# A change to a kernel

A Trainium2 kernel in raw Bass. Each change is traced through the code before it is run; then its result is given, and at the end why.

## The inputs

From the reference program:

~~~python
kernel_name = 'mk_conv_seq_d2_conv_nchw256_r2_d65dff'
~~~

The reference program's inputs, by name, type and shape:

~~~text
x: float32 [16, 128, 32, 32]
L0_conv_gn_scale: float32 [128]
L0_conv_gn_bias: float32 [128]
L0_conv_Wq: float32 [128, 128]
L0_conv_bq: float32 [128]
L0_conv_Wk: float32 [128, 128]
L0_conv_bk: float32 [128]
L0_conv_Wv: float32 [128, 128]
L0_conv_bv: float32 [128]
L0_conv_Wp: float32 [128, 128]
L0_conv_bp: float32 [128]
L1_conv_gn_w: float32 [128]
L1_conv_gn_b: float32 [128]
L1_conv_qkv_w: float32 [384, 128]
L1_conv_qkv_b: float32 [384]
L1_conv_proj_w: float32 [128, 128]
L1_conv_proj_b: float32 [128]
~~~

## The kernel

This version passes the check below. Parts that the changes do not touch are left out, as marked.

~~~python
from contextlib import ExitStack
import math
import concourse.bass as bass
from concourse import mybir
F32 = mybir.dt.float32
F32R = mybir.dt.float32r
ALU = mybir.AluOpType
ACT = mybir.ActivationFunctionType
AX = mybir.AxisListType
C = 128
N = 1024
HALF = 512
KT = N // C
HEADS = 4
DH = C // HEADS
SPLIT = 3 * DH
STEPS = 2 * KT
NVEC = 12
RING = 4
SCALE = 1.0 / math.sqrt(C)
EPS = (1e-6, 1e-5)
WQ, WK, WV, WP = range(4)
GAMMA, BETA, BQ, BK, BV, BP = range(6)
GAPS = 4 * STEPS
MAXES = 2 * KT * HEADS
FIRST = MAXES // 2
def folded(pieces):
    out = []
    for name, arg, offset, *at in pieces:
        for back in range(4):
            here = [g - GAPS * back if g is not None and g // GAPS == back else None for g in at]
            if any(g is not None for g in here):
                out.append((name, arg, offset - back, *here))
    return out
TILE_GAPS, TILE_FIRST = 8, 41
def tile_pieces(t, first):
    return [("score1", (t, 0), 0, first, None, None),
            ("score1", (t, 1), 0, first + 1, None, None),
            ("max1", t, 0, None, None, first + 1),
            ("exp1", t, 0, None, first + 1, None),
            ("rinv", t, 0, None, None, first + 3),
            ("turn", t, 0, first + 3, first + 3, None),
            ("pv1a", t, 0, first + 5, first + 6, None),
            ("pv1b", t, 0, first + 6, None, None)]
BLOCK1 = [(p[0], p[1], -1) + p[3:] for t in range(KT) for p in tile_pieces(t, TILE_FIRST + TILE_GAPS * t)] + [
    ("out", 0, -1, GAPS + 13, None, GAPS + 13), ("out", 1, -1, GAPS + 42, None, GAPS + 43),
]
VALUES = [("pv", n, 0, 8 * n + 11, None, None) for n in range(STEPS // 2)]
MAX_EARLY = (
    19, 25, 27, 27, 28, 35, 36, 36, 38, 43, 44, 47, 51, 53, 53, 57, 59, 60, 64, 65, 66, 67, 67, 68, 69, 71, 76, 77,
    78, 81, 82, 83, 86, 87,
)
MAX_LATE = (
    19, 24, 25, 28, 29, 30, 31, 31, 33, 34, 41, 44, 45, 47, 48, 50, 51, 54, 55, 59, 60, 62, 62, 67, 68, 69, 73, 73,
    74, 79,
)
MAX_AT = sorted([(g, 0) for g in MAX_EARLY] + [(g, 1) for g in MAX_LATE])
EARLY_MAX = [("max", n, 1, g, None, g) for n, (g, late) in enumerate(MAX_AT) if not late]
LATE_MAX = [("max", n, 1, g, None, g) for n, (g, late) in enumerate(MAX_AT) if late]
SHIFTS = [
    ("gather", 0, 1, None, None, 55), ("shift", 0, 1, 58, None, 58), ("gather", 1, 1, None, None, GAPS + 24),
    ("shift", 1, 1, GAPS + 28, None, GAPS + 28),
]
NEXT0 = [
    ("stats0", 0, 2, None, None, 40), ("mean0", 0, 2, 46, None, 46), ("var0", 0, 2, 49, None, 49),
    ("affine0", 0, 2, None, None, 61), ("norm0", 0, 2, None, GAPS + 1, None),
    ("q0", 0, 2, GAPS + 5, GAPS + 5, GAPS + 5), ("q0", 1, 2, GAPS + 5, GAPS + 5, GAPS + 5),
    ("k0", 0, 2, GAPS + 6, GAPS + 6, GAPS + 8), ("k0", 1, 2, GAPS + 7, GAPS + 7, GAPS + 8),
    ("v0", 0, 2, GAPS + 11, GAPS + 11, None), ("v0", 1, 2, GAPS + 20, GAPS + 20, None),
]
CHAIN = [
    ("save", 0, 0, None, 34, None), ("sums", 0, 0, 45, 45, None), ("recip", (0, 0), 0, None, None, 49),
    ("recip", (0, 1), 0, None, None, 52), ("recip", (0, 2), 0, None, None, 54), ("recip", (0, 3), 0, None, None, 57),
    ("proj", 0, 0, 61, None, 61), ("stats1", 0, 0, None, None, 62), ("save", 1, 0, None, GAPS + 2, None),
    ("sums", 1, 0, GAPS + 7, GAPS + 7, None), ("recip", (1, 0), 0, None, None, GAPS + 10),
    ("recip", (1, 1), 0, None, None, GAPS + 11), ("recip", (1, 2), 0, None, None, GAPS + 15),
    ("recip", (1, 3), 0, None, None, GAPS + 15), ("proj", 1, 0, GAPS + 19, None, GAPS + 19),
    ("stats1", 1, 0, None, None, GAPS + 20), ("mean1", 0, 0, GAPS + 22, None, GAPS + 22),
    ("var1", 0, 0, GAPS + 23, None, GAPS + 24), ("affine1", 0, 0, None, None, GAPS + 27),
    ("norm1", 0, 0, None, GAPS + 31, None), ("q1", 0, 0, GAPS + 36, GAPS + 36, GAPS + 37),
    ("q1", 1, 0, GAPS + 36, GAPS + 36, GAPS + 37), ("k1", 0, 0, GAPS + 38, GAPS + 38, GAPS + 39),
    ("k1", 1, 0, GAPS + 38, GAPS + 38, GAPS + 39), ("v1", 0, 0, GAPS + 40, GAPS + 40, None),
    ("v1", 1, 0, GAPS + 41, GAPS + 41, None),
]
ROUND = folded(EARLY_MAX + BLOCK1 + VALUES + CHAIN + NEXT0 + SHIFTS + LATE_MAX)
ADD_THEN = {
    2: (("scale", 1, -1),), 4: (("form", 0, 0),), 6: (("rstd", 1, -1),), 20: (("rstd", 0, 2), ("scale", 0, 0),),
}
HEAD = [
    ("norm0", 0, 0, None, 0, None), ("stats0", 0, 1, None, None, 0),
    ("q0", 0, 0, 1, 1, 1), ("k0", 0, 0, 2, 2, 2), ("mean0", 0, 1, 3, None, 3), ("k0", 1, 0, 4, 4, 4),
    ("q0", 1, 0, 5, 5, 5), ("var0", 0, 1, 6, None, 6),
] + [("max", n, 0, 10 + n, None, 10 + n) for n in range(FIRST)] + [
    ("v0", 0, 0, 18, 18, None), ("v0", 1, 0, 19, 19, None), ("affine0", 0, 1, None, None, 20),
    ("gather", 0, 0, None, None, 10 + FIRST), ("shift", 0, 0, 11 + FIRST, None, 11 + FIRST)]
HEAD_GAPS = 12 + FIRST
FIRST_MAX = [*range(4), *(g for g in range(10, 24) for _ in range(2))]
ROUND_FIRST = [p for p in ROUND if (p[0] not in ("max", "gather", "shift") or p[2]) and p[:3] != ("pv", 0, 0)] + [
    ("pv", 0, 0, 8, None, None)] + [
    ("max", FIRST + n, 0, g, None, g) for n, g in enumerate(FIRST_MAX)] + [
    ("gather", 1, 0, None, None, 24), ("shift", 1, 0, 25, None, 25)]
END_AT = {(KT - 5 + n, -2): g for n, g in enumerate((1, 9, 18, 27, 36))}
END_AT.update({(0, -1): 46, (1, -1): 55})
def end_tile_pieces(t, offset, first):
    return [("score1", (t, 0), offset, first, None, None), ("score1", (t, 1), offset, first + 1, None, None),
            ("max1", t, offset, None, None, first + 1), ("exp1", t, offset, None, first + 1, None),
            ("rinv", t, offset, None, None, first + 3), ("turn", t, offset, first + 4, first + 4, None),
            ("pv1a", t, offset, first + 7, first + 8, None), ("pv1b", t, offset, first + 8, None, None)]
TILE_PIECES = ("score1", "max1", "exp1", "rinv", "turn", "pv1a", "pv1b")
END_PIECES = [("out", 1, -2, 45, None, 45), ("pv", 0, 0, 8, None, None)] + [
    (name, arg, -1, g, g, g) for name, arg, g in (("q1", 0, 38), ("q1", 1, 38), ("k1", 0, 40), ("k1", 1, 40))] + [
    ("v1", 0, -1, 45, 45, None), ("v1", 1, -1, 45, 45, None)]
ROUND_END = [p for p in ROUND if p[0] not in TILE_PIECES and p[:3] not in [q[:3] for q in END_PIECES]] + [
    p for (t, offset), first in END_AT.items() for p in end_tile_pieces(t, offset, first)] + END_PIECES
DIRECT = 2
LAST_TILE, LAST_FIRST, LAST_SPACE = 2, 3, 4
def last_tile_pieces(t, offset, first):
    return [("score1", (t, 0), offset, first, None, None), ("score1", (t, 1), offset, first, None, None),
            ("max1", t, offset, None, None, first), ("exp1", t, offset, None, first + 1, None),
            ("rinv", t, offset, None, None, first + 2), ("turn", t, offset, first + 5, first + 5, None),
            ("pv1a", t, offset, first + 10, first + 10, None), ("pv1b", t, offset, first + 10, None, None)]
def tile_of(piece):
    return piece[1][0] if piece[0] == "score1" else piece[1]
LAST_TILES = [(t, -2) for t in range(LAST_TILE, KT)] + [(t, -1) for t in range(KT)]
LAST_AT = {tile: LAST_FIRST + LAST_SPACE * n for n, tile in enumerate(LAST_TILES)}
LAST_BLOCK1 = [p for tile in LAST_TILES for p in last_tile_pieces(*tile, LAST_AT[tile])]
LAST_CHAIN = [
    ("save", 1, -1, None, 4, None), ("sums", 1, -1, 4, 4, None), ("recip", (1, 0), -1, None, None, 5),
    ("recip", (1, 1), -1, None, None, 5), ("recip", (1, 2), -1, None, None, 8), ("recip", (1, 3), -1, None, None, 8),
    ("proj", 1, -1, 14, None, 14), ("stats1", 1, -1, None, None, 14),
    ("mean1", 0, -1, 16, None, 15), ("var1", 0, -1, 17, None, 16), ("affine1", 0, -1, None, None, 17),
    ("norm1", 0, -1, None, 18, None),
    ("q1", 0, -1, 22, 22, 22), ("q1", 1, -1, 22, 22, 22), ("k1", 0, -1, 24, 24, 24), ("k1", 1, -1, 24, 24, 24),
    ("v1", 0, -1, 34, 34, None), ("v1", 1, -1, 34, 34, None),
]
ROUND_LAST = [p for p in folded(VALUES) if p[2] == -1] + LAST_CHAIN + LAST_BLOCK1 + [
    ("out", 0, -2, LAST_AT[3, -2] + 11, None, LAST_AT[3, -2] + 11),
    ("out", 1, -2, LAST_AT[KT - 1, -2] + 11, None, LAST_AT[KT - 1, -2] + 11),
    ("out", 0, -1, LAST_AT[3, -1] + 11, None, LAST_AT[3, -1] + 11),
    ("out", 1, -1, LAST_AT[KT - 1, -1] + 11, None, LAST_AT[KT - 1, -1] + 11),
]
LAST_GAPS = LAST_AT[KT - 1, -1] + 12
PE, SC, VE = 3, 4, 5
BANKED = {"max": VE, "q0": VE, "k0": VE, "q1": VE, "k1": VE, "v0": SC, "v1": SC, "mean0": VE, "var0": VE, "mean1": VE,
          "var1": VE, "shift": VE, "sums": SC, "proj": VE, "out": VE}
IN_ACC = ("q0", "k0", "q1", "k1")
def rounds_of(images):
    return [("head", 0, HEAD_GAPS)] + [("round", i, GAPS if i < images else LAST_GAPS) for i in range(images + 1)]
def pieces_of(kind, i, engine, gap, images):
    table = (HEAD if kind == "head" else ROUND_FIRST if i == 0 else ROUND_END if i == images - 1
             else ROUND_LAST if i == images else ROUND)
    return [(p[0], p[1], i + p[2]) for p in table if p[engine] == gap and 0 <= i + p[2] < images]
def all_pieces(engine, images):
    out, before = [], 0
    for kind, i, gaps in rounds_of(images):
        out += [(piece, before + gap) for gap in range(gaps) for piece in pieces_of(kind, i, engine, gap, images)]
        before += gaps
    return out
def in_head(piece):
    return head_maximum(piece) or (piece[2] == 0 and piece[0] in ("q0", "k0", "v0"))
def head_maximum(piece):
    return piece[0] == "max" and piece[2] == 0 and piece[1] < FIRST
BANKS = 5
FIRST_PIECES = [(("mean0", 0, 0), -1), (("var0", 0, 0), -1)]
def bank_uses(images):
    back = {VE: dict(all_pieces(VE, images)), SC: dict(all_pieces(SC, images))}
    uses, counts, last, free = {}, [[0, 0] for _ in range(BANKS)], [None] * BANKS, [(-1, 0)] * BANKS
    for piece, _ in FIRST_PIECES + all_pieces(PE, images):
        if piece[0] in BANKED:
            shared = (0, 1, 3, 4) if in_head(piece) else (0, 1)
            in_acc = piece[0] in IN_ACC and piece[1] == 0 and piece != ("k0", 0, 0)
            b = 2 if in_acc else min(shared, key=lambda n: free[n])
            uses[piece] = (b, sum(counts[b]), counts[b][0], counts[b][1], last[b])
            last[b] = BANKED[piece[0]]
            free[b] = (back[last[b]].get(piece, -1), len(uses))
            counts[b][0 if last[b] == VE else 1] += 1
    return uses
def bass_two_attention_blocks(nc, x, weights, vectors, constants, out):
    images = x.shape[0]
    x_dram = x.rearrange("b c h w -> b c (h w)")
    out_dram = out.rearrange("b c h w -> b c (h w)")
    uses = bank_uses(images)
    TWO_SETS = KT * (images - 2) + LAST_TILE
    def bank_of(piece):
        return uses[piece][0]
    def filled(piece):
        return uses[piece][1] + 1
    def given_back(piece):
        return uses[piece][2 if BANKED[piece[0]] == VE else 3] + 1
    def tile_set(j, t):
        return (t - LAST_TILE) % 2 if KT * j + t >= TWO_SETS else 0
    def tiles_before(j, t):
        T = KT * j + t
        return T if T <= TWO_SETS else T - 1
    def block_of(i, half, kt):
        return i * 2 * (KT - 1) + half * (KT - 1) + kt - 1
    def ring_slot(i, half, kt):
        return block_of(i, half, kt) % RING
    with ExitStack() as ctx:
        def sb(name, shape, dt=F32):
            return ctx.enter_context(nc.sbuf_tensor(name, shape, dt))
        def ps(name, shape, dt=F32):
            return ctx.enter_context(nc.psum_tensor(name, shape, dt))
        def sem(name):
            return ctx.enter_context(nc.semaphore(name))
        wts = sb("wts", [C, 8, C])
        vecs = sb("vecs", [C, NVEC])
        consts = sb("consts", [C, 3, C])
        wq_scaled = sb("wq_scaled", [C, 2, C])
        bq_scaled = sb("bq_scaled", [C, 2])
        wp_scaled = sb("wp_scaled", [C, C])
        wv_turned = sb("wv_turned", [C, C])
        wv_proj = sb("wv_proj", [C, C])
        proj_bias = sb("proj_bias", [C, 2])
        ones = sb("ones", [C, DH])
        minus_half = sb("minus_half", [C, 1])
        xin = sb("xin", [C, N])
        x1 = sb("x1", [C, 3, N])
        xh = sb("xh", [C, N])
        part = [sb(n, [C, N], F32R) for n in ("q_hi", "q_lo", "k_hi", "k_lo")]
        part1 = [sb(n, [C, N], F32R) for n in ("q1_hi", "q1_lo", "k1_hi", "k1_lo")]
        qs = sb("q_stack", [C, 3, HEADS, HALF], F32R)
        ks = sb("k_stack", [C, 2, HEADS, N], F32R)
        v0 = sb("v0", [C, 2, KT, C])
        v1 = sb("v1", [C, KT, C])
        probs = sb("probs", [C, RING, HEADS, HALF])
        sum0 = sb("sum0", [C, 2, HEADS, HALF])
        probs1 = sb("probs1", [C, N])
        turned = sb("turned", [C, N])
        mixed1 = sb("mixed1", [C, KT, C])
        mix = sb("mix", [C, N])
        rb = sb("rb", [C, N])
        halfmax = sb("halfmax", [C, HEADS, KT, 2])
        rowmax = sb("rowmax", [C, 2, HEADS * KT // 2])
        neg = sb("neg", [HEADS * KT // 2, C], F32R)
        negmax = sb("negmax", [C, KT])
        rowsum = sb("rowsum", [C, KT])
        rowinv = sb("rowinv", [C, KT])
        stats = [sb(f"stats{b}", [C, 2, 6]) for b in range(2)]
        mv = [sb(f"mv{b}", [C, 2]) for b in range(2)]
        gn = [sb(f"gn{b}", [C, 7]) for b in range(2)]
        DIFF, NEGMEAN, VARIN, VAREPS, RSTD, GAIN, OFFSET = range(7)
        parts_dram = nc.dram_tensor("parts_dram", (4, C, N), F32).ap()
        scores = ps("scores", [C, 3, HALF])
        acc = ps("acc", [C, HALF])
        scores1 = ps("scores1", [C, N])
        banks = [ps(f"bank{b}", [C, HALF]) for b in range(2)] + [acc, scores1[:, 0:HALF], scores1[:, HALF:N]]
# ... lines 248 to 257 left out
        GN_STEPS = 5
# ... lines 259 to 265 left out
        STACK_DMAS = 3
# ... lines 267 to 272 left out
        ADDS = 2 * (KT - 1)
# ... lines 274 to 285 left out
        PREP_PE, PREP_VE = 4, 9
        def w(b, which):
            return wts[:, 4 * b + which, :]
        def vec(b, which):
            return vecs[:, 6 * b + which:6 * b + which + 1]
        identity = consts[:, 0, :]
        def max_of(n):
            return n // FIRST * 4 + n // 4 % 4, n // 16 % 2, n % 4
        def halves(h):
            return slice(HALF * h, HALF * (h + 1))
        def tile(t):
            return slice(C * t, C * (t + 1))
        def head(h):
            return slice(DH * h, DH * (h + 1))
        def score_bank(i, index):
            return scores[:, (4 * STEPS * i + index) % 3, :]
        def q_half(i, half):
            return (2 * i + half) % 3
        def score1_pair(j, t):
            return scores[:, 0:2, :].rearrange("p b n -> p (b n)") if tile_set(j, t) else scores1[:, :]
        def out1(j, t):
            return scores[:, 2, 0:C] if KT * j + t >= TWO_SETS else scores1[:, 0:C]
        def probs1_of(j, t):
            return probs[:, 0, 0:2, :].rearrange("p h n -> p (h n)") if tile_set(j, t) else probs1[:, :]
        def turned_of(j, t):
            return probs[:, 0, 2:4, :].rearrange("p h n -> p (h n)") if tile_set(j, t) else turned[:, :]
        def hi_count(b, which, half, i):
            order = ((0, 0), (1, 0), (1, 1), (0, 1)) if (b, i) == (0, 0) else ((0, 0), (0, 1), (1, 0), (1, 1))
            return 4 * i + order.index((which, half)) + 1
        def has0(i):
            return 0 <= i < images
        block = ctx.enter_context(nc.Block())
        @block.sync
        def _(sp):
# ... lines 320 to 322 left out
            def load_x(i):
                sp.wait_ge(norm_done[0], i)
                sp.dma_start(xin[:, :], x_dram[i]).then_inc(xin_loaded, 16)
            def put_parts(i):
                for n, which in enumerate(("q0", "k0")):
                    sp.wait_ge(hi_done[0], max(hi_count(0, n, half, i) for half in range(2)))
                    sp.dma_start(parts_dram[2 * n], part[2 * n][:, :].bitcast(F32)).then_inc(parts_out[n], 16)
                    for piece in [(which, h, i) for h in range(2)]:
                        sp.wait_ge(bank_free[bank_of(piece)][VE], given_back(piece))
                    sp.dma_start(parts_dram[2 * n + 1], part[2 * n + 1][:, :].bitcast(F32)).then_inc(parts_out[n], 16)
            def stack_queries(i, half):
                sp.wait_ge(parts_out[0], 32 * (i + 1))
                if 2 * i + half >= 3:
                    sp.wait_ge(score_full, 4 * KT * (2 * i + half - 2) + (half == 0))
                for group, k in enumerate((0, 1, 0)):
                    sp.dma_start(qs[DH * group:DH * (group + 1), q_half(i, half), :, :].bitcast(F32),
                                 parts_dram[k][:, halves(half)].rearrange("(h r) n -> r h n", h=HEADS)).then_inc(
                                     stacked_q[half], 16)
            def stack_keys(i, half):
                sp.wait_ge(parts_out[1], 32 * (i + 1))
                for group, k in enumerate((2, 2, 3)):
                    sp.dma_start(ks[DH * group:DH * (group + 1), i % 2, :, halves(half)].bitcast(F32),
                                 parts_dram[k][:, halves(half)].rearrange("(h r) n -> r h n", h=HEADS)).then_inc(
                                     stacked_k[half], 16)
            def load_shift(i, half):
                piece = ("shift", half, i)
                sp.wait_ge(bank_free[bank_of(piece)][VE], given_back(piece))
                sp.dma_start(qs[SPLIT:SPLIT + 1, q_half(i, half), :, :].rearrange(
                    "p h (t n) -> p (h t) n", n=C).bitcast(F32), neg[:, :].bitcast(F32)).then_inc(shift_loaded, 16)
            def store(i, half):
                piece = ("out", half, i)
                sp.wait_ge(bank_free[bank_of(piece)][VE], given_back(piece))
                sp.dma_start(out_dram[i][:, halves(half)], x1[:, i % 3, halves(half)]).then_inc(stored, 16)
# ... lines 356 to 364 left out
            for i in range(images):
                if has0(i + 2):
                    load_x(i + 2)
                if has0(i + 1):
                    put_parts(i + 1)
                    stack_queries(i + 1, 0)
# ... lines 371 to 374 left out
                load_shift(i, 1)
                if has0(i + 1):
                    stack_queries(i + 1, 1)
                if i >= 2:
                    store(i - 2, 1)
                if i >= 2 and has0(i + 1):
                    sp.wait_ge(stored, 32 * (i - 1))
                    sp.dma_start(x1[:, (i + 1) % 3, :], x_dram[i + 1]).then_inc(x1_loaded, 16)
                if has0(i + 1):
                    load_shift(i + 1, 0)
            for i in range(images - 2, images):
# ... lines 386 to 389 left out
        def _(pool):
# ... lines 391 to 394 left out
            def rstd(b, i):
                piece = (f"var{b}", 0, i)
                pool.wait_ge(bank_free[bank_of(piece)][VE], given_back(piece))
                pool.tensor_tensor(gn[b][:, RSTD:RSTD + 1], gn[b][:, VAREPS:VAREPS + 1], minus_half[:, :],
                                   ALU.pow).then_inc(rstd_done[b], 1)
            def form_x1(i):
                pool.wait_ge(x1_loaded, 16 * max(i + 1, 3))
                pool.tensor_scalar(x1[:, i % 3, :], x1[:, i % 3, :], math.sqrt(0.5), proj_bias[:, 0:1], ALU.mult,
                                   ALU.add).then_inc(x1_formed, 1)
            def scale(half, i):
                pool.wait_ge(recip_done, 4 * (2 * i + half + 1))
                pool.wait_ge(saved, 2 * i + half + 1)
                pool.tensor_tensor(mix[:, halves(half)], mix[:, halves(half)], rb[:, halves(half)],
                                   ALU.mult).then_inc(scaled, 1)
            def add(i, half, kt, two):
                pool.wait_ge(exp_done, 4 * (STEPS * i + KT * half + kt) + 2 * two + 2)
                total = sum0[:, half, 2 * two:2 * two + 2, :]
                if kt == 1:
                    pool.wait_ge(pv_done, STEPS * i + KT * half + 1)
                else:
                    pool.wait_ge(added[two], block_of(i, half, kt))
                pool.tensor_tensor(total, total, probs[:, ring_slot(i, half, kt), 2 * two:2 * two + 2, :],
                                   ALU.add).then_inc(added[two], 1)
# ... lines 418 to 423 left out
            for i in range(images):
                for n in range(2 * ADDS - (2 * DIRECT if i == images - 1 else 0)):
                    half, kt, two = n // ADDS, n // 2 % (KT - 1) + 1, n % 2
                    add(i, half, kt, two)
                    for piece, arg, offset in ADD_THEN.get(n, ()):
                        if has0(i + offset):
                            if piece == "form":
                                form_x1(i + offset)
                            elif piece == "scale":
                                scale(arg, i + offset)
                            else:
                                rstd(arg, i + offset)
            scale(1, images - 1)
            rstd(1, images - 1)
        @block.scalar
        def _(act):
            def exp(i, index):
                n, h = divmod(index, 4)
                half, kt = divmod(n, KT)
                if h == 0 and kt == 0:
                    if i:
                        piece = ("sums", half, i - 1)
                        act.wait_ge(bank_full[bank_of(piece)], filled(piece))
                elif h == 0 and block_of(i, half, kt) >= RING:
                    before = block_of(i, half, kt) - RING
                    bi, rest = divmod(before, 2 * (KT - 1))
# ... lines 450 to 455 left out
            def save(i, half):
                act.wait_ge(pv_done, STEPS * i + KT * (half + 1))
                if i:
                    piece = ("proj", half, i - 1)
                    act.wait_ge(bank_full[bank_of(piece)], filled(piece))
                act.copy(mix[:, halves(half)], acc[:, :]).then_inc(saved, 1)
            def exp1(j, t):
                act.wait_ge(negmax_done, KT * j + t + 1)
                if KT * j + t:
                    act.wait_ge(turned_full, tiles_before(j, t))
                act.activation(probs1_of(j, t), score1_pair(j, t), ACT.Exp, bias=negmax[:, t:t + 1],
                               accum_out=rowsum[:, t:t + 1]).then_inc(exp1_done, 1)
            def evict(j, t):
                act.wait_ge(turned_full, KT * j + t + 1)
                if KT * j + t:
                    act.wait_ge(pv1_done, tiles_before(j, t))
                act.copy(turned_of(j, t), score1_pair(j, t)).then_inc(evicted, 1)
            def oevict(j, t):
                act.wait_ge(pv1_done, KT * j + t + 1)
                act.wait_ge(rinv_done, KT * j + t + 1)
                if j:
                    before = ("out", t // 4, j - 1)
                    act.wait_ge(bank_full[bank_of(before)], filled(before))
                act.activation(mixed1[:, t, :], out1(j, t), ACT.Identity,
                               scale=rowinv[:, t:t + 1]).then_inc(oevicted, 1)
            def norm(b, i):
                act.wait_ge(affine_done[b], i + 1)
                if b == 0 and i == 1:
                    act.wait_ge(xin_loaded, 16 * (i + 1))
                before = ("v1", 1, i - 3) if b == 0 else ("v0", 1, min(i + 2, images - 1))
                if before[2] >= 0:
                    act.wait_ge(bank_full[bank_of(before)], filled(before))
# ... lines 488 to 493 left out
            def high(b, which, half, i):
                piece = ("qk"[which] + str(b), half, i)
                p = bank_of(piece)
                act.wait_ge(bank_full[p], filled(piece))
                if (which, half) == (0, 0) and i and b == 0:
                    if i == 1:
                        act.wait_ge(rowmax_done, 1)
                    for stacked in (*stacked_q, *stacked_k):
                        act.wait_ge(stacked, 16 * STACK_DMAS * i)
                elif (which, half) == (0, 0) and i:
                    act.wait_ge(score1_full, 2 * KT * i)
                bias = bq_scaled[:, b:b + 1] if which == 0 else vec(b, BK)
                act.activation((part, part1)[b][2 * which][:, halves(half)], banks[p][:, :], ACT.Identity,
                               bias=bias).then_inc(hi_done[b], 1)
            def value(b, half, i):
                piece = (f"v{b}", half, i)
                p = bank_of(piece)
                act.wait_ge(bank_full[p], filled(piece))
                if b == 0 and half == 0 and i >= 2:
                    act.wait_ge(pv_done, STEPS * (i - 1))
                if b == 1 and half == 0 and i:
                    act.wait_ge(pv1_done, KT * i)
                dst = v0[:, i % 2, :, :] if b == 0 else v1[:, :, :]
                act.copy(dst[:, 4 * half:4 * half + 4, :].rearrange("p t n -> p (t n)"),
                         banks[p][:, :]).then_inc(bank_free[p][SC], 1)
            def row_sums(i, half):
                piece = ("sums", half, i)
                p = bank_of(piece)
                act.wait_ge(bank_full[p], filled(piece))
                if i:
                    act.wait_ge(scaled, 2 * i + half - 1)
                act.copy(rb[:, halves(half)], banks[p][:, :]).then_inc(bank_free[p][SC], 1)
# ... lines 526 to 530 left out
            for kind, i, gaps in rounds_of(images):
                for gap in range(gaps):
                    if kind == "round" and has0(i):
                        exp(i, gap)
                    for name, arg, img in pieces_of(kind, i, SC, gap, images):
                        if name == "turn":
                            evict(img, arg)
                        elif name == "pv1a":
                            oevict(img, arg)
                        elif name == "exp1":
                            exp1(img, arg)
                        elif name == "save":
                            save(img, arg)
                        elif name in ("norm0", "norm1"):
                            norm(int(name[-1]), img)
                        elif name in ("q0", "q1", "k0", "k1"):
                            high(int(name[-1]), "qk".index(name[0]), arg, img)
                        elif name in ("v0", "v1"):
                            value(int(name[-1]), arg, img)
                        elif name == "sums":
                            row_sums(img, arg)
        @block.vector
        def _(dve):
            def col(b, n):
                return gn[b][:, n:n + 1]
# ... lines 556 to 566 left out
            def group_mean(b, i):
                piece = (f"mean{b}", 0, i)
                p = bank_of(piece)
                dve.wait_ge(bank_full[p], filled(piece))
                dve.tensor_tensor(col(b, DIFF), mv[b][:, 0:1], banks[p][:, 0:1], ALU.subtract)
                dve.tensor_scalar(col(b, NEGMEAN), banks[p][:, 0:1], -1.0, None,
                                  ALU.mult).then_inc(bank_free[p][VE], 1)
                dve.wait_ge(bank_free[p][VE], given_back(piece))
                dve.tensor_scalar(col(b, VARIN), col(b, DIFF), col(b, DIFF), mv[b][:, 1:2], ALU.mult,
                                  ALU.add).then_inc(gn_step[b], 1)
            def group_var(b, i):
                piece = (f"var{b}", 0, i)
                p = bank_of(piece)
                dve.wait_ge(bank_full[p], filled(piece))
                dve.tensor_scalar(col(b, VAREPS), banks[p][:, 0:1], EPS[b], None,
                                  ALU.add).then_inc(bank_free[p][VE], 1)
            def affine(b, i):
                dve.wait_ge(rstd_done[b], i + 1)
                dve.tensor_scalar(col(b, GAIN), col(b, RSTD), vec(b, GAMMA), None, ALU.mult).then_inc(gn_step[b], 1)
                dve.wait_ge(gn_step[b], GN_STEPS * (i + 1))
                dve.tensor_scalar(col(b, OFFSET), col(b, NEGMEAN), col(b, GAIN), vec(b, BETA), ALU.mult,
                                  ALU.add).then_inc(affine_done[b], 1)
            def low(b, which, half, i):
                piece = ("qk"[which] + str(b), half, i)
                p = bank_of(piece)
                hi, lo = (part, part1)[b][2 * which:2 * which + 2]
                dve.wait_ge(hi_done[b], hi_count(b, which, half, i))
                bias = bq_scaled[:, b:b + 1] if which == 0 else vec(b, BK)
                dve.scalar_tensor_tensor(out=lo[:, halves(half)], in0=banks[p][:, :], scalar=bias,
                                         in1=hi[:, halves(half)].bitcast(F32), op0=ALU.add,
                                         op1=ALU.subtract).then_inc(bank_free[p][VE], 1)
            def maximum(n, i):
                piece = ("max", n, i)
                p = bank_of(piece)
                t, half, h = max_of(n)
                dve.wait_ge(bank_full[p], filled(piece))
                dve.tensor_reduce(halfmax[:, h, t, half:half + 1], banks[p][:, :], AX.X,
                                  ALU.max).then_inc(bank_free[p][VE], 1)
            def gather(half, i):
                for n in range(2):
                    piece = ("max", FIRST * (half + 1) - 1 - n, i)
                    dve.wait_ge(bank_free[bank_of(piece)][VE], given_back(piece))
                tiles = slice(KT // 2 * half, KT // 2 * (half + 1))
                dve.tensor_reduce(rowmax[:, half, :].rearrange("p (h t) -> p h t", h=HEADS),
                                  halfmax[:, :, tiles, :], AX.X, ALU.max).then_inc(rowmax_done, 1)
            def shift(half, i):
                piece = ("shift", half, i)
                p = bank_of(piece)
                dve.wait_ge(bank_full[p], filled(piece))
                if 2 * i + half:
                    dve.wait_ge(shift_loaded, 16 * (2 * i + half))
                dve.tensor_scalar(neg[:, :], banks[p][0:HEADS * KT // 2, 0:C], -1.0, None,
                                  ALU.mult).then_inc(bank_free[p][VE], 1)
            def recip(half, quarter, i):
                if quarter == 0:
                    piece = ("sums", half, i)
                    dve.wait_ge(bank_free[bank_of(piece)][SC], given_back(piece))
                cut = rb[:, HALF * half + C * quarter:HALF * half + C * (quarter + 1)]
                dve.reciprocal(cut, cut).then_inc(recip_done, 1)
            def residual(half, i):
                piece = ("proj", half, i)
                p = bank_of(piece)
                dve.wait_ge(bank_full[p], filled(piece))
                dve.wait_ge(x1_formed, i + 1)
                res = x1[:, i % 3, halves(half)]
                dve.tensor_tensor(res, banks[p][:, :], res, ALU.add).then_inc(bank_free[p][VE], 1)
            def max1(j, t):
                dve.wait_ge(score1_full, 2 * (KT * j + t + 1))
                dve.tensor_reduce(negmax[:, t:t + 1], score1_pair(j, t), AX.X, ALU.max,
                                  negate=True).then_inc(negmax_done, 1)
            def rinv(j, t):
                dve.wait_ge(exp1_done, KT * j + t + 1)
                dve.reciprocal(rowinv[:, t:t + 1], rowsum[:, t:t + 1]).then_inc(rinv_done, 1)
            def output(half, j):
                piece = ("out", half, j)
                p = bank_of(piece)
                dve.wait_ge(bank_full[p], filled(piece))
                res = x1[:, j % 3, halves(half)]
                dve.scalar_tensor_tensor(out=res, in0=banks[p][:, :], scalar=proj_bias[:, 1:2], in1=res,
                                         op0=ALU.add, op1=ALU.add).then_inc(bank_free[p][VE], 1)
            half_stats(0, 0, 0)
            half_stats(0, 1, 0)
            dve.wait_ge(const_loaded, 48)
            group_mean(0, 0)
            for b in range(2):
                dve.tensor_scalar(wq_scaled[:, b, :], w(b, WQ), SCALE, None, ALU.mult).then_inc(prep_ve, 1)
                dve.tensor_scalar(bq_scaled[:, b:b + 1], vec(b, BQ), SCALE, None, ALU.mult).then_inc(prep_ve, 1)
            group_var(0, 0)
            dve.tensor_scalar(wp_scaled[:, :], w(0, WP), math.sqrt(0.5), None, ALU.mult).then_inc(prep_ve, 1)
            dve.wait_ge(prep_pe, 3)
            dve.tensor_copy(wv_turned[:, :], scores1[:, 0:C]).then_inc(prep_ve, 1)
            dve.tensor_scalar(proj_bias[:, 0:1], acc[:, 0:1], vec(0, BP), math.sqrt(0.5), ALU.add,
                              ALU.mult).then_inc(prep_ve, 1)
            dve.tensor_scalar(proj_bias[:, 1:2], scores[:, 0, 0:1], vec(1, BP), None, ALU.add).then_inc(prep_ve, 1)
            affine(0, 0)
            dve.wait_ge(prep_pe, 4)
            dve.tensor_copy(wv_proj[:, :], scores1[:, HALF:HALF + C]).then_inc(prep_ve, 1)
            for kind, i, gaps in rounds_of(images):
                for gap in range(gaps):
                    for name, arg, img in pieces_of(kind, i, VE, gap, images):
                        if name == "max":
                            maximum(arg, img)
                        elif name == "stats0":
                            half_stats(0, 0, img)
                            half_stats(0, 1, img)
                        elif name == "stats1":
                            half_stats(1, arg, img)
                        elif name in ("mean0", "mean1"):
                            group_mean(int(name[-1]), img)
                        elif name in ("var0", "var1"):
                            group_var(int(name[-1]), img)
                        elif name in ("affine0", "affine1"):
                            affine(int(name[-1]), img)
                        elif name in ("q0", "q1", "k0", "k1"):
                            low(int(name[-1]), "qk".index(name[0]), arg, img)
                        elif name == "gather":
                            gather(arg, img)
                        elif name == "shift":
                            shift(arg, img)
                        elif name == "recip":
                            recip(*arg, img)
                        elif name == "proj":
                            residual(arg, img)
                        elif name == "max1":
                            max1(img, arg)
                        elif name == "rinv":
                            rinv(img, arg)
                        elif name == "out":
                            output(arg, img)
        @block.tensor
        def _(pe):
            def score(i, index):
                n, h = divmod(index, 4)
                half, kt = divmod(n, KT)
                if i == 0 and index == 0:
                    pe.wait_ge(prep_pool, 3)
                if kt == 0 and h == 0:
                    pe.wait_ge(shift_loaded, 16 * (2 * i + half + 1))
                    pe.wait_ge(stacked_q[half], 16 * STACK_DMAS * (i + 1))
                    for keys in range(2):
                        pe.wait_ge(stacked_k[keys], 16 * STACK_DMAS * (i + 1))
                if 4 * STEPS * i + index >= 3:
                    pe.wait_ge(exp_done, 4 * STEPS * i + index - 2)
                pe.matmul(score_bank(i, index), ks[0:SPLIT + 1, i % 2, h, tile(kt)],
                          qs[0:SPLIT + 1, q_half(i, half), h, :], start=True, stop=True).then_inc(score_full, 1)
            def pv(i, n):
                half, kt = divmod(n, KT)
                if n == 0:
                    piece = ("v0", 1, i)
                    pe.wait_ge(bank_free[bank_of(piece)][SC], given_back(piece))
                if kt == 0:
                    if 2 * i + half:
                        pe.wait_ge(saved, 2 * i + half)
                    piece = ("k0", 0, i + 1) if half == 0 else ("k1", 0, i - 1)
                    if has0(piece[2]):
                        pe.wait_ge(bank_free[2][VE], given_back(piece))
                pe.wait_ge(exp_done, 4 * (STEPS * i + n + 1))
                for h in range(HEADS):
                    src = sum0[:, half, h, :] if kt == 0 else probs[:, ring_slot(i, half, kt), h, :]
                    mm = pe.matmul(acc[head(h), :], v0[:, i % 2, kt, head(h)], src, start=kt == 0, stop=kt == KT - 1,
                                   tile_position=(0, DH * h))
                mm.then_inc(pv_done, 1)
            def score1(j, t, half):
                if t == 0 and half == 0:
                    for piece in [(which, h, j) for which in ("q1", "k1") for h in range(2)]:
                        pe.wait_ge(bank_free[bank_of(piece)][VE], given_back(piece))
                    if j == 0:
                        for n in range(FIRST):
                            pe.wait_ge(bank_free[bank_of(("max", n, 0))][VE], given_back(("max", n, 0)))
                T = KT * j + t
                if half == 0 and T == TWO_SETS + 1:
                    pe.wait_ge(exp_done, 4 * STEPS * images)
                elif half == 0 and T:
                    pe.wait_ge(oevicted if T <= TWO_SETS else evicted, tiles_before(j, t))
                q_hi, q_lo, k_hi, k_lo = part1
                dst = score1_pair(j, t)[:, halves(half)]
                pe.matmul(dst, q_hi[:, tile(t)], k_hi[:, halves(half)], start=True, stop=False)
                pe.matmul(dst, q_hi[:, tile(t)], k_lo[:, halves(half)], start=False, stop=False)
                pe.matmul(dst, q_lo[:, tile(t)], k_hi[:, halves(half)], start=False,
                          stop=True).then_inc(score1_full, 1)
            def turn(j, t):
                pe.wait_ge(exp1_done, KT * j + t + 1)
                for kt in range(KT):
                    mm = pe.transpose(score1_pair(j, t)[:, tile(kt)], probs1_of(j, t)[:, tile(kt)], identity)
                mm.then_inc(turned_full, 1)
            def pv1(j, t, part_of):
                if part_of == 0:
                    if t == 0:
                        before = ("v1", 1, j)
                        pe.wait_ge(bank_free[bank_of(before)][SC], given_back(before))
                    pe.wait_ge(evicted, KT * j + t + 1)
                    if KT * j + t > TWO_SETS:
                        pe.wait_ge(oevicted, KT * j + t)
                for kt in range(4 * part_of, 4 * part_of + 4):
                    mm = pe.matmul(out1(j, t), turned_of(j, t)[:, tile(kt)], v1[:, kt, :], start=kt == 0,
                                   stop=kt == KT - 1)
                if part_of == 1:
                    mm.then_inc(pv1_done, 1)
            def work(piece):
                name, arg, i = piece
                p, n, by_ve, by_sc, last = uses[piece]
                if n:
                    pe.wait_ge(bank_free[p][last], by_ve if last == VE else by_sc)
                if p == 2 and (name == "q1" or i):
                    pe.wait_ge(saved, 2 * (i - 1) if name[-1] == "0" else min(2 * i + 3, 2 * images))
                dst = banks[p]
                b = int(name[-1]) if name[-1] in "01" else 0
                if name == "max":
                    t, half, h = max_of(arg)
                    if head_maximum(piece):
                        if arg in (0, FIRST // 2):
                            for part_of in (("q0", 0, 0), ("k0", half, 0)):
                                pe.wait_ge(bank_free[bank_of(part_of)][VE], given_back(part_of))
                        for n, (q, k) in enumerate(((0, 2), (0, 3), (1, 2))):
                            mm = pe.matmul(dst[:, :], part[q][head(h), tile(t)], part[k][head(h), halves(half)],
                                           start=n == 0, stop=n == 2, tile_position=(DH * h, 0))
                        mm.then_inc(bank_full[p], 1)
                        return
                    if arg % FIRST == 0:
                        pe.wait_ge(stacked_q[arg // FIRST], 16 * STACK_DMAS * (i + 1))
                    if arg in (0, FIRST // 2) or (arg, i) == (FIRST, 0):
                        pe.wait_ge(stacked_k[half], 16 * STACK_DMAS * (i + 1))
                    mm = pe.matmul(dst[:, :], qs[0:SPLIT, q_half(i, arg // FIRST), h, tile(t % 4)],
                                   ks[0:SPLIT, i % 2, h, halves(half)], start=True, stop=True)
                elif name[0] in "qk":
                    pe.wait_ge(norm_done[b], i + 1)
                    weight = wq_scaled[:, b, :] if name[0] == "q" else w(b, WK)
                    mm = pe.matmul(dst[:, :], weight, xh[:, halves(arg)], start=True, stop=True)
                elif name in ("v0", "v1"):
                    weight = w(0, WV) if b == 0 else wv_proj[:, :]
                    for t in range(4):
                        mm = pe.matmul(dst[:, tile(t)], xh[:, tile(4 * arg + t)], weight, start=True, stop=True)
                elif name in ("mean0", "mean1"):
                    pe.wait_ge(gn_step[b], GN_STEPS * i + 3)
                    mm = pe.matmul(dst[:, 0:1], consts[:, 1 + b, :], mv[b][:, 0:1], start=True, stop=True)
                elif name in ("var0", "var1"):
                    pe.wait_ge(gn_step[b], GN_STEPS * i + 4)
                    mm = pe.matmul(dst[:, 0:1], consts[:, 1 + b, :], gn[b][:, VARIN:VARIN + 1], start=True, stop=True)
                elif name == "shift":
                    pe.wait_ge(rowmax_done, 2 * i + arg + 1)
                    mm = pe.transpose(dst[0:HEADS * KT // 2, 0:C], rowmax[:, arg, :], identity)
                elif name == "sums":
                    direct = range(KT - DIRECT, KT) if (i, arg) == (images - 1, 1) else ()
                    for two in range(2):
                        pe.wait_ge(added[two], (KT - 1) * (2 * i + arg + 1) - len(direct))
                    for kt in (0, *direct):
                        for h in range(HEADS):
                            src = probs[:, ring_slot(i, arg, kt), h, :] if kt else sum0[:, arg, h, :]
                            mm = pe.matmul(dst[head(h), :], ones[:, :], src, start=kt == 0,
                                           stop=kt == (direct[-1] if direct else 0), tile_position=(0, DH * h))
                elif name == "proj":
                    pe.wait_ge(scaled, 2 * i + arg + 1)
                    mm = pe.matmul(dst[:, :], wp_scaled[:, :], mix[:, halves(arg)], start=True, stop=True)
                elif name == "out":
                    pe.wait_ge(oevicted, KT * i + 4 * (arg + 1))
                    for t in range(4):
                        mm = pe.transpose(dst[:, tile(t)], mixed1[:, 4 * arg + t, :], identity)
                mm.then_inc(bank_full[p], 1)
            pe.wait_ge(const_loaded, 48)
            work(("mean0", 0, 0))
            pe.matmul(acc[:, 0:1], w(0, WP), vec(0, BV), start=True, stop=True).then_inc(prep_pe, 1)
            pe.matmul(scores[:, 0, 0:1], w(1, WP), vec(1, BV), start=True, stop=True).then_inc(prep_pe, 1)
            pe.transpose(scores1[:, 0:C], w(1, WV), identity).then_inc(prep_pe, 1)
            work(("var0", 0, 0))
            pe.wait_ge(prep_ve, 6)
            pe.matmul(scores1[:, HALF:HALF + C], wv_turned[:, :], w(1, WP), start=True, stop=True).then_inc(prep_pe, 1)
            pe.wait_ge(prep_ve, PREP_VE)
            for kind, i, gaps in rounds_of(images):
                for gap in range(gaps):
                    if kind == "round" and has0(i):
                        score(i, gap)
                    for piece in pieces_of(kind, i, PE, gap, images):
                        name, arg, img = piece
                        if name == "pv":
                            pv(img, 2 * arg)
                            pv(img, 2 * arg + 1)
                        elif name == "score1":
                            score1(img, *arg)
                        elif name in ("pv1a", "pv1b"):
                            pv1(img, arg, "ab".index(name[-1]))
                        elif name == "turn":
                            turn(img, arg)
                        else:
                            work(piece)
def kernel(**inputs):
    import numpy as np
    import concourse.bacc as bacc
    from concourse.bass_utils import run_bass_kernel_spmd as run
    a = {k: np.ascontiguousarray(v) for k, v in inputs.items()}
    wq1, wk1, wv1 = a["L1_conv_qkv_w"].reshape(3, C, C)
    weights = np.ascontiguousarray(np.stack(
        [a["L0_conv_Wq"], a["L0_conv_Wk"], a["L0_conv_Wv"], a["L0_conv_Wp"],
         wq1.T, wk1.T, wv1.T, a["L1_conv_proj_w"].T], axis=1))
    bq1, bk1, bv1 = a["L1_conv_qkv_b"].reshape(3, C)
    vectors = np.ascontiguousarray(np.stack(
        [a["L0_conv_gn_scale"], a["L0_conv_gn_bias"], a["L0_conv_bq"], a["L0_conv_bk"], a["L0_conv_bv"],
         a["L0_conv_bp"], a["L1_conv_gn_w"], a["L1_conv_gn_b"], bq1, bk1, bv1, a["L1_conv_proj_b"]], axis=1))
    channel = np.arange(C)
    constants = np.stack(
        [np.eye(C)] + [(channel[:, None] // g == channel[None, :] // g) / g for g in (C // 32, C // 8)],
        axis=1).astype(np.float32)
    arrays = {"x_dram": a["x"], "weights_dram": weights, "vectors_dram": vectors,
              "constants_dram": np.ascontiguousarray(constants)}
    nc = bacc.Bacc("TRN2", target_bir_lowering=False, num_devices=1)
    args = [nc.dram_tensor(n, v.shape, mybir.dt.from_np(v.dtype), kind="ExternalInput").ap() for n, v in arrays.items()]
    out = nc.dram_tensor("out_0_dram", a["x"].shape, F32, kind="ExternalOutput").ap()
    bass_two_attention_blocks(nc, *args, out)
    return run(nc, [arrays], core_ids=[0]).results[0]["out_0_dram"]
~~~

## The check

Each version is built for the chip and then run in the instruction-level simulator with its race detector on. The run must end, and the outputs must be finite and agree with the reference within bounds. A version can fail by a data race, a semaphore race, a deadlock, NaN or inf, wrong values, a read of memory that it has not written, or a refusal by the build. The simulator fills memory that was never written with NaN and refuses most reads of bytes that still belong to an earlier tile.

## Change 1, to the kernel above

~~~diff
--- before.py
+++ after.py
@@ -96,24 +96,23 @@
 HEAD_GAPS = 12 + FIRST
 FIRST_MAX = [*range(4), *(g for g in range(10, 24) for _ in range(2))]
 ROUND_FIRST = [p for p in ROUND if (p[0] not in ("max", "gather", "shift") or p[2]) and p[:3] != ("pv", 0, 0)] + [
-    ("pv", 0, 0, 8, None, None)] + [
+    ("pv_a", 0, 0, 5, None, None), ("pv_b", 0, 0, 11, None, None)] + [
     ("max", FIRST + n, 0, g, None, g) for n, g in enumerate(FIRST_MAX)] + [
     ("gather", 1, 0, None, None, 24), ("shift", 1, 0, 25, None, 25)]
-END_AT = {(KT - 5 + n, -2): g for n, g in enumerate((1, 9, 18, 27, 36))}
-END_AT.update({(0, -1): 46, (1, -1): 55})
 def end_tile_pieces(t, offset, first):
     return [("score1", (t, 0), offset, first, None, None), ("score1", (t, 1), offset, first + 1, None, None),
             ("max1", t, offset, None, None, first + 1), ("exp1", t, offset, None, first + 1, None),
             ("rinv", t, offset, None, None, first + 3), ("turn", t, offset, first + 4, first + 4, None),
-            ("pv1a", t, offset, first + 7, first + 8, None), ("pv1b", t, offset, first + 8, None, None)]
+            ("pv1a", t, offset, first + 6, first + 7, None), ("pv1b", t, offset, first + 7, None, None)]
+END_AT = {(n % KT, n // KT - 2): TILE_FIRST + TILE_GAPS * n - GAPS for n in range(3, 3 + KT)}
 TILE_PIECES = ("score1", "max1", "exp1", "rinv", "turn", "pv1a", "pv1b")
-END_PIECES = [("out", 1, -2, 45, None, 45), ("pv", 0, 0, 8, None, None)] + [
-    (name, arg, -1, g, g, g) for name, arg, g in (("q1", 0, 38), ("q1", 1, 38), ("k1", 0, 40), ("k1", 1, 40))] + [
-    ("v1", 0, -1, 45, 45, None), ("v1", 1, -1, 45, 45, None)]
-ROUND_END = [p for p in ROUND if p[0] not in TILE_PIECES and p[:3] not in [q[:3] for q in END_PIECES]] + [
-    p for (t, offset), first in END_AT.items() for p in end_tile_pieces(t, offset, first)] + END_PIECES
+END_PIECES = [("out", 0, -2, 16, None, 16), ("pv_a", 0, 0, 5, None, None), ("pv_b", 0, 0, 11, None, None),
+              ("affine1", 0, -1, None, None, 30), ("norm1", 0, -1, None, 33, None)]
+ROUND_END = [p for p in ROUND if p[0] not in TILE_PIECES and p[:3] != ("pv", 0, 0)
+             and p[:3] not in [q[:3] for q in END_PIECES]] + END_PIECES
+END_TILES = folded([p for (t, offset), first in END_AT.items() for p in end_tile_pieces(t, offset, first)])
 DIRECT = 2
-LAST_TILE, LAST_FIRST, LAST_SPACE = 2, 3, 4
+LAST_TILE, LAST_FIRST, LAST_SPACE = 3, 3, 4
 def last_tile_pieces(t, offset, first):
     return [("score1", (t, 0), offset, first, None, None), ("score1", (t, 1), offset, first, None, None),
             ("max1", t, offset, None, None, first), ("exp1", t, offset, None, first + 1, None),
@@ -133,7 +132,9 @@
     ("q1", 0, -1, 22, 22, 22), ("q1", 1, -1, 22, 22, 22), ("k1", 0, -1, 24, 24, 24), ("k1", 1, -1, 24, 24, 24),
     ("v1", 0, -1, 34, 34, None), ("v1", 1, -1, 34, 34, None),
 ]
-ROUND_LAST = [p for p in folded(VALUES) if p[2] == -1] + LAST_CHAIN + LAST_BLOCK1 + [
+LATER = [p for p in END_TILES if p[2] == -2 and tile_of(p) < LAST_TILE]
+ROUND_END += [p for p in END_TILES if p not in LATER]
+ROUND_LAST = LATER + [p for p in folded(VALUES) if p[2] == -1] + LAST_CHAIN + LAST_BLOCK1 + [
     ("out", 0, -2, LAST_AT[3, -2] + 11, None, LAST_AT[3, -2] + 11),
     ("out", 1, -2, LAST_AT[KT - 1, -2] + 11, None, LAST_AT[KT - 1, -2] + 11),
     ("out", 0, -1, LAST_AT[3, -1] + 11, None, LAST_AT[3, -1] + 11),
@@ -161,6 +162,7 @@
 def head_maximum(piece):
     return piece[0] == "max" and piece[2] == 0 and piece[1] < FIRST
 BANKS = 5
+NOT_IN_ACC = (("k0", 0, 0), ("q0", 0, 1), ("k0", 0, 1))
 FIRST_PIECES = [(("mean0", 0, 0), -1), (("var0", 0, 0), -1)]
 def bank_uses(images):
     back = {VE: dict(all_pieces(VE, images)), SC: dict(all_pieces(SC, images))}
@@ -168,7 +170,7 @@
     for piece, _ in FIRST_PIECES + all_pieces(PE, images):
         if piece[0] in BANKED:
             shared = (0, 1, 3, 4) if in_head(piece) else (0, 1)
-            in_acc = piece[0] in IN_ACC and piece[1] == 0 and piece != ("k0", 0, 0)
+            in_acc = piece[0] in IN_ACC and piece[1] == 0 and piece not in NOT_IN_ACC
             b = 2 if in_acc else min(shared, key=lambda n: free[n])
             uses[piece] = (b, sum(counts[b]), counts[b][0], counts[b][1], last[b])
             last[b] = BANKED[piece[0]]
@@ -718,7 +720,7 @@
                     if 2 * i + half:
                         pe.wait_ge(saved, 2 * i + half)
                     piece = ("k0", 0, i + 1) if half == 0 else ("k1", 0, i - 1)
-                    if has0(piece[2]):
+                    if has0(piece[2]) and piece not in NOT_IN_ACC:
                         pe.wait_ge(bank_free[2][VE], given_back(piece))
                 pe.wait_ge(exp_done, 4 * (STEPS * i + n + 1))
                 for h in range(HEADS):
@@ -837,8 +839,9 @@
                         score(i, gap)
                     for piece in pieces_of(kind, i, PE, gap, images):
                         name, arg, img = piece
-                        if name == "pv":
+                        if name in ("pv", "pv_a"):
                             pv(img, 2 * arg)
+                        if name in ("pv", "pv_b"):
                             pv(img, 2 * arg + 1)
                         elif name == "score1":
                             score1(img, *arg)
@@ -846,7 +849,7 @@
                             pv1(img, arg, "ab".index(name[-1]))
                         elif name == "turn":
                             turn(img, arg)
-                        else:
+                        elif name in BANKED:
                             work(piece)
 def kernel(**inputs):
     import numpy as np
~~~

### Trace

1. The diff, hunk by hunk.
 - `ROUND_FIRST`: `("pv", 0, 0, 8, …)` becomes `pv_a` at gap 5 and `pv_b` at gap 11. Touches `acc`, `sum0`, `probs`, `pv_done`.
 - End tiles: `pv1a`/`pv1b` go to first+6/+7, and `END_AT` now spans eight tiles. `END_PIECES` loses its q1/k1/v1 entries and moves `out 0`, `affine1` and `norm1`. Touches `scores1`, `turned`, `xh` and the banks.
 - `LAST_TILE` goes from 2 to 3, while `LAST_FIRST` and `LAST_SPACE` stay 3 and 4. Touches `TWO_SETS`, `tile_set`, `LAST_TILES`, `LAST_AT`, `LAST_GAPS`.
 - `LATER`: spilled pieces of early tiles move into `ROUND_LAST`.
 - `NOT_IN_ACC`: q0 and k0, half 0, of image 1 leave bank 2 (`acc`) for banks 0 and 1, and one wait in `pv` is skipped.
 - PE dispatch: `pv_a`, `pv_b`, and a final `elif name in BANKED`.

2. Dispatch. For `pv_a` the first `if` runs `pv(img, 0)`. The second `if` is false, and the chain ends at `elif name in BANKED`, where `pv_a` is absent, so nothing more runs. `pv_b` runs `pv(img, 1)`. Every other PE name (max, q, k, v, mean, var, shift, sums, proj, out) is a key of `BANKED`, so no piece is dropped.

3. Does `pv_a` at gap 5 wait for something PE issues later? It waits `exp_done` ≥ 4*(16i+1), which is four exponentials of this image. `score(i, 0..5)` precede it. In the end round it also waits `saved` ≥ 2i. That save sits at ACT gap 2 and needs `pv_done` from pv pair 7 of the previous image, at 8*7+11 = 67, folded to gap 3. PE gap 3 comes before gap 5. `pv_b` at gap 11 needs eight exponentials, with twelve scores issued. The body of `exp` is only partly printed, but nothing printed makes it depend on gap 5 or later.

4. Is `acc` still protected when `pv(0, 0)` skips its wait? `("k0", 0, 1)` is in `NOT_IN_ACC`, so `bank_free[2][VE]` is not waited on there. The remaining earlier user of bank 2 is q0 (0, image 0). The head maxima on PE wait `for part_of in (("q0", 0, 0), …): pe.wait_ge(bank_free…)` before `pv(0, 0)`. `low` raises that count after `high` has raised `hi_done`, so both readers are finished. The moved pieces take a bank through `bank_uses`; `work` looks it up in `uses`, and `high` and `low` look up the same entry by `bank_of`. That closes.

5. End round tiles. For n = 3..10, `END_AT` gives (3,-2):1, (4,-2):9, (5,-2):17, (6,-2):25, (7,-2):33, (0,-1):41, (1,-1):49, (2,-1):57. These are the tiles left between the previous round and tile 3 of the next. For (2,-1): turn at 61, `pv1a` on PE at 63, ACT's `oevict` at 64, `pv1b` at 64. `folded` sends the last two to offset -2, gap 0. `LATER` takes exactly these (tile 2 < 3) into `ROUND_LAST`, where i = images and the image is images-2. The numbering agrees.

6. Moved end pieces. `affine1` at VE 30 and `norm1` at ACT 33 precede q1 at PE 36. `out 0` of images-3 at 16 follows tile 3's `oevict` at ACT 8. q1 in `acc` waits `saved` ≥ 2(images-2)+3, the save at ACT gap 34, itself fed by pv pair 3 at PE gap 35. PE reaches q1 at 36 after that. `v1` at 40 and 41 precedes `pv1a` of tile (0,-1) at 47. No cycle here.

7. The switch to two sets. `TWO_SETS` = 8(images-2)+3. Tile 3 of images-2 has T = `TWO_SETS` and set (3-3)%2 = 0; tile 4 has set 1. For the last image, tile 0 has (0-3)%2 = 1, and five steps after set 0 is also 1. Score bank 2, used by `out1`, is safe because PE's pv at gap 3 waited for all exponentials. The arithmetic is consistent.

8. Last round, positions. `LAST_TILES` is now tiles 3..7 at -2 (five) followed by tiles 0..7 at -1. `LAST_AT[0,-1]` is the sixth entry, n = 5: 3 + 4*5 = 23. In the version before, six tiles came first, giving 3 + 4*6 = 27.

9. Do the inputs of tile (0,-1) exist by gap 23? `LAST_CHAIN` keeps `("q1", 0, -1, 22, 22, 22)`, `("q1", 1, …)` at 22, `("k1", 0, -1, 24, 24, 24)` and `("k1", 1, -1, 24, …)`. So k1 of image images-1 is issued by PE at gap 24. But `score1` for t = 0, half = 0 begins:
 `for piece in [(which, h, j) for which in ("q1", "k1") for h in range(2)]:`
 `pe.wait_ge(bank_free[bank_of(piece)][VE], given_back(piece))`.
 With j = images-1, PE at gap 23 waits for k1's two banks to be given back.

10. Can that count be reached without k1? `given_back` is `uses[piece][2] + 1`, that is, the VectorE-emptied uses of that bank before k1, plus one for k1 itself. `bank_uses` numbers pieces in PE order, so only k1's own `low` or a later use of the bank can supply the last increment, and both need matmuls at PE gap 24 or later. `low` for k1 waits `hi_done`, `high` waits `bank_full`, and that comes from the matmul `work(("k1", 0, images-1))`, sitting behind the wait on the same queue. PE issues its stream in order; the loading ahead that the Trainium skill describes for TensorE concerns weight loads only, not passing a blocked wait. The cycle is closed on every schedule and for any image count.

11. A second instance: `pv1a` of (0,-1) now lies at 23+10 = 33 and waits `bank_free` of `("v1", 1, j)`, whose matmuls are at PE gap 34 in `LAST_CHAIN`. Before, it was 37 against 34. This confirms that the chain was not shifted with the tiles.

12. Remaining places in the last round: `out 0` of images-2 at LAST_AT[3,-2]+11 = 14 follows `oevict` at ACT 13; `out 1` at 3+16+11 = 30 follows tile 7's at 29. The `score1` of T = `TWO_SETS` at gap 3 waits `oevicted` ≥ T, met by `LATER` at gap 0. These hold.

13. Weighing. The rescheduled first and end rounds show no race in the printed lines. The certain fault is in the last round: PE waits at gap 23 for k1 that it would issue at gap 24. The forecast is a deadlock.

Verdict before the run: it deadlocks (chance of passing: 3 in 100).

### Result

The version deadlocked.

~~~text
DeadlockException: Deadlock detected!
simulate(): machine quiescent with 19 timeline(s) still parked — deadlock:
  core 0 I-10837: parked on SemWait { wait: SyncWait { sync_type: semaphore, id: 148, ant_name: Some("score1_full"), wait_mode: sem_ge_imm, wait_value: Some(242), wait_reg: None }, receive_overhead_ns: 7 }
  core 0 I-21211: parked on SemWait { wait: SyncWait { sync_type: semaphore, id: 116, ant_name: Some("bank_free_ve2"), wait_mode: sem_ge_imm, wait_value: Some(61), wait_reg: None }, receive_overhead_ns: 12 }
  core 0 I-21498: parked on SemWait { wait: SyncWait { sync_type: semaphore, id: 96, ant_name: Some("barrier_Pool_Activation_PE_DVE_SP_gather"), wait_mode: sem_ge_imm, wait_value: Some(4), wait_reg: None }, receive_overhead_ns: 8 }
[cut]
~~~

## Trying a fix

Steps 9 to 11 found it. `score1_full` at 242 is `max1` of T = 120, tile 0 of image 15; `bank_free_ve2` at 61 is its k1 half 0, the last bank-2 use. The cut message omits step 11's v1; both chain entries must move earlier.

~~~diff
--- before.py
+++ after.py
@@ -130,6 +130,6 @@
     ("mean1", 0, -1, 16, None, 15), ("var1", 0, -1, 17, None, 16), ("affine1", 0, -1, None, None, 17),
     ("norm1", 0, -1, None, 18, None),
-    ("q1", 0, -1, 22, 22, 22), ("q1", 1, -1, 22, 22, 22), ("k1", 0, -1, 24, 24, 24), ("k1", 1, -1, 24, 24, 24),
-    ("v1", 0, -1, 34, 34, None), ("v1", 1, -1, 34, 34, None),
+    ("q1", 0, -1, 22, 22, 22), ("q1", 1, -1, 22, 22, 22), ("k1", 0, -1, 23, 23, 23), ("k1", 1, -1, 23, 23, 23),
+    ("v1", 0, -1, 33, 33, None), ("v1", 1, -1, 33, 33, None),
 ]
 LATER = [p for p in END_TILES if p[2] == -2 and tile_of(p) < LAST_TILE]
~~~

`LAST_CHAIN` precedes `LAST_BLOCK1` in `ROUND_LAST`, so at gap 23 k1 goes before `score1` on PE and `max1` on VectorE, and at gap 33 v1 goes before `pv1a` on PE and `oevict` on ScalarE. The v1 copy needs 120 `pv1_done`, reached at PE gap 29. The new risk is small: v1 now follows `out` 1 at gap 30 in bank order, which `bank_uses` recounts. A race hidden by the deadlock remains possible. Chance of passing: 87 in 100.

The patched version passed the check.

The run confirms that k1 at 23 and v1 at 33 end the deadlock and that the check finds no race behind it. The patch cures the fault and keeps `LAST_TILE` at 3; it was not run on a chip. "must move earlier" is too strong: later tiles in `LAST_AT` would restore both orders. "v1 now follows" names no risk that is new with the patch: the failing version had v1 at 34 after `out` 1 at 30. Neither line was tested alone.

## Why change 1 failed

The deciding rule comes from the code: a wait must not precede, on the same in-order queue, an instruction on which its count depends, directly or through other engines. The vector queue closed a second loop, with `max1` at 23 ahead of `low` for k1 at 24. Before the change, tile (0, -1) at 27 kept both orders. A chip would hang too, since matmuls stay in program order by the Trainium skill.

The trace in hindsight. Steps 8 to 10 decided it, and they hold. Step 10 did not see that the vector queue is also closed. Step 4 called q0 of image 0 the remaining earlier user of bank 2; the preparation also writes and reads `acc`, and `pe.wait_ge(prep_ve, PREP_VE)` covers that use.

Step 11's second cycle was real in the code: `pv1a` at 33 before v1 at 34. The failing run stops at gap 23, before it. In the patched version both stand at 33, and v1 goes first only because `LAST_CHAIN` precedes `LAST_BLOCK1`. The pass also supports, for the simulator, the readings of steps 3 to 6 about the split pv, `NOT_IN_ACC` and the end round, whose lines the repair leaves alone. Step 3 leaned on the partly left-out `exp`, and said so.

To carry over. When a change alters a list whose positions set issue gaps, recompute each gap and compare it with separately hard-coded gaps of the pieces it waits for, directly or through other engines, on every in-order queue that carries both. Where two gaps are equal, the order in the table decides.
